# A change to a kernel

A Trainium2 kernel in raw Bass. Each change is traced through the code before it is run; then its result is given, and at the end why.

## The inputs

From the reference program:

~~~python
kernel_name = 'mk_gnn_ffn_d1_gnn_r8_4e9784'
~~~

The reference program's inputs, by name, type and shape:

~~~text
x: float32 [2500, 256]
src: int32 [42500]
dst: int32 [42500]
edge_type_8: int32 [42500]
L0_gnn_W1: float32 [8, 256, 256]
L0_gnn_self_w1: float32 [256, 256]
L0_gnn_b1: float32 [256]
L0_gnn_W2: float32 [8, 256, 256]
L0_gnn_self_w2: float32 [256, 256]
L0_gnn_b2: float32 [256]
L0_ffn_Wr: float32 [256, 8]
L0_ffn_br: float32 [8]
L0_ffn_W1: float32 [8, 256, 512]
L0_ffn_b1: float32 [8, 512]
L0_ffn_W2: float32 [8, 512, 256]
L0_ffn_b2: float32 [8, 256]
L0_ffn_gamma: float32 [256]
L0_ffn_beta: float32 [256]
~~~

## The kernel

This version passes the check below. Parts that the changes do not touch are left out, as marked.

~~~python
from contextlib import ExitStack
import numpy as np
import concourse.bass as bass
from concourse import mybir
F32 = mybir.dt.float32
I32 = mybir.dt.int32
F16 = mybir.dt.float16
U32 = mybir.dt.uint32
ALU = mybir.AluOpType
ACT = mybir.ActivationFunctionType
AX = mybir.AxisListType
DVE_ENGINE = mybir.EngineType.DVE
P = 128
N, D, R, E = 2500, 256, 8, 42500
F, NE = 512, 8
LN_EPS = 1e-5
CAPACITY = float(-(-N * 5 // (4 * NE)))
EC = 128
NCH = -(-E // EC)
CFULL = E // EC
CLAST = E - CFULL * EC
ROWS = -(-NCH // P)
CTAIL = NCH - (ROWS - 1) * P
NEWTON = [1.0, -0.5, 0.0625, -0.5 * 0.0625 ** 3]
RSQRT_N = 10
# ... lines 26 to 49 stand in the diff
RSQRT_MAGIC = float(0x5F3759DF)
KT = D // P
FT = F // P
FH = F // 2
WSCALE = 64.0
# ... lines 55 to 62 stand in the diff
    lnx = nc.dram_tensor("lnx", [N, D], F32, kind="Internal").ap()
    h1 = nc.dram_tensor("h1", [N, D], F32, kind="Internal").ap()
    table = [lnx, h1]
    ctx = ExitStack()
    with ctx:
        def sb(name, shape, dt=F32):
# ... lines 69 to 80 stand in the diff
        edge_i = ring[:, 0:3 * ROWS * P].bitcast(I32).rearrange("p (a j e) -> p a j e", a=3, j=ROWS)
        stage = sb("stage", [P, KT * R, TN])
        edge_f = stage[:, :, :].rearrange("p k n -> p (k n)")[:, 0:3 * ROWS * P].rearrange(
            "p (a j e) -> p a j e", a=3, j=ROWS)
        selfT = sb("selfT", [P, KT, TN])
        xft32 = sb("xft32", [P, KT, TN])
        keyT = sb("keyT", [P, NCH])
        idx = sb("idx", [P, NCH], I32)
        idx_slot = sb("idx_slot", [P, 2 * GR], I32)
        base_row = sb("base_row", [1, ROWS * P], I32)
        ident = sb("ident", [P, P])
        pattern = sb("pattern", [P, SC])
# ... lines 93 to 104 left out
        x_in = [sem(f"x_in{i}") for i in range(3)]
        consts = sem("consts")
        consts_v = sem("consts_v")
# ... lines 108 to 113 left out
        ln_stat = sem("ln_stat")
        pro = sem("pro")
# ... lines 116 to 123 left out
        lnx_out = sem("lnx_out")
        w_in = sem("w_in")
        idx_ready = sem("idx_ready")
        gathered = [sem(f"gathered{i}") for i in range(GR)]
        onehot_ready = sem("onehot_ready")
        chunk_mm = sem("chunk_mm")
        chunk_add = sem("chunk_add")
# ... lines 131 to 171 left out
        o_ready = sem("o_ready")
        o_out = [sem(f"o_out{i}") for i in range(4)]
# ... lines 174 to 190 left out
        ebound_i = small[:, 28:28 + ROWS].bitcast(I32)
# ... lines 192 to 203 left out
        zero = small[:, 126:127].rearrange("p (a b) -> p a b", a=1)
        brow = small[0:1, 96:104]
        sumc = small[:, 104:104 + KT]
        WrT = small[:, 108:108 + KT * NE].rearrange("p (k e) -> p k e", k=KT)
        def x1_view(t, m):
# ... lines 209 to 221 stand in the diff
        hid = carve(2 * 2 * FT * FG).bitcast(F16).rearrange("p (b k s n) -> p b k s n", b=2, k=2 * FT, s=2)
        flat = bulk[:, :, :].rearrange("p t d -> p (t d)")
        w1e = flat[:, 0:2 * KT * F].rearrange("p (e k f) -> p e k f", e=2, k=KT)
        w2e = flat[:, 2 * KT * F:2 * KT * F + 2 * FT * D].rearrange("p (e k d) -> p e k d", e=2, k=FT)
        g32 = [ring[:, i * FG:(i + 1) * FG] for i in range(HR)]
        gam = carve(D)
        b1rows = carve(P)
# ... lines 229 to 235 stand in the diff
        ln_var = ln_cols[:, 9 * NT:10 * NT]
        ln_tmp = ln_cols[:, 10 * NT:11 * NT]
        ln_shift = ln_cols[:, 11 * NT:12 * NT]
        fin_stats = keyT[:, 0:18].rearrange("p (t s) -> p t s", s=6)
        fin_mv = keyT[:, 18:24].rearrange("p (t s) -> p t s", s=2)
        fin_cols = keyT[:, 24:33].rearrange("p (k t) -> p k t", t=3)
        def general(eng, L, chunk, windows=()):
# ... lines 243 to 273 left out
            return eng.scalar_tensor_tensor(out=y, in0=t, scalar=3.0 / (a * a), in1=y, op0=ALU.subtract, op1=ALU.mult)
        XB = [(0, 7), (7, 14), (14, NT)]
# ... lines 276 to 286 stand in the diff
            full = (ROWS - 1) * P * EC
            for a, lst in enumerate(lists):
                eng.dma_start(edge_i[:, a, 0:ROWS - 1, :],
                              lst[0:full].rearrange("(j p e) -> p j e", p=P, e=EC)).then_inc(edges_in[a], 16)
            eng.wait_ge(edge_clear, 1)
            for a, lst in enumerate(lists):
                eng.dma_start(edge_i[0:CTAIL - 1, a, ROWS - 1, :],
                              lst[full:CFULL * EC].rearrange("(p e) -> p e", e=EC)).then_inc(edges_in[a], 16)
                if a == 0:
                    eng.dma_start(edge_i[CTAIL - 1:CTAIL, a, ROWS - 1, :],
                                  lst[E - EC:E].rearrange("(p e) -> p e", p=1)).then_inc(edges_in[a], 16)
                else:
                    eng.dma_start(edge_i[CTAIL - 1:CTAIL, a, ROWS - 1, EC - CLAST:EC],
                                  lst[E - CLAST:E].rearrange("(p e) -> p e", p=1)).then_inc(edges_in[a], 16)
                if a == 1:
# ... lines 302 to 313 stand in the diff
                eng.dma_start(gbias[:, :], gB[L].rearrange("(a d) -> a d", a=1)).then_inc(w_in, 16)
            def load_rows(L, t, m):
                T = L * NT + t
                eng.wait_ge(self_turned, T + 1)
                eng.dma_start(selfrow[0:m, :], table[L][bass.ds(TN * t, m), :]).then_inc(self_in, 16)
                if L == 1:
                    eng.wait_ge(x1_ready, t + 1)
                    eng.dma_start(resid[0:m, :], x[bass.ds(TN * t, m), :]).then_inc(resid_in, 16)
            def store_h(t, m):
                eng.wait_ge(h_ready, t + 2)
                eng.dma_start(h1[bass.ds(TN * t, m), :], hout[0:m, :]).then_inc(h_out, 16)
# ... lines 325 to 331 stand in the diff
                load_weights(L)
                load_rows(L, 0, TN)
                with eng.Fori(0, NT - 2) as t:
# ... lines 335 to 344 stand in the diff
            eng.dma_start(gam, gamma.rearrange("(a d) -> a d", a=1).to_broadcast([P, D])).then_inc(ffn_const_in, 16)
            eng.wait_ge(route, ROUTE_TOP)
# ... lines 347 to 355 left out
            for k, e in enumerate(ex_i):
                eng.dma_start(w2e[:, k, :, :],
                              W2[bass.ds(e, 1), :, :].rearrange("a (k p) d -> p (a k) d", p=P)).then_inc(expert_rest, 16)
                eng.dma_start(b2rows[:, k, :], b2[bass.ds(e, 1), :].to_broadcast([P, D])).then_inc(expert_rest, 16)
            with eng.Fori(0, FGROUPS) as q:
# ... lines 361 to 370 stand in the diff
                n[0] += 1
                ins.then_inc(checks, 1)
                eng.wait_ge(checks, n[0])
# ... lines 374 to 378 left out
            step(eng.tensor_scalar(emax, emax, float(WIN - 1), 0.0, ALU.subtract, ALU.max))
            step(eng.tensor_tensor(emax, emax, ebound, ALU.add))
            for j in range(ROWS):
                m = P if j < ROWS - 1 else CTAIL
                ins = eng.tensor_tensor(echk[0:m, j:j + 1], emax[0:m, j:j + 1], eupper[0:m, j:j + 1], ALU.add)
            step(ins)
            for j in range(1, ROWS):
                step(eng.tensor_tensor(echk[:, 0:1], echk[:, 0:1], echk[:, j:j + 1], ALU.add))
            eng.sem_inc(check_ready, 1)
        @block.gpsimd
# ... lines 389 to 397 stand in the diff
                              base=0, pattern=[[-1, P]], channel_multiplier=1).then_inc(consts, 1)
            for a in range(3):
# ... lines 400 to 403 left out
            for j in range(ROWS):
                eng.tensor_scalar(edge_f[:, 0, j, :], edge_f[:, 0, j, :], emin[:, j:j + 1], float(R),
                                  ALU.subtract, ALU.mult).then_inc(keys, 1)
            eng.wait_ge(keys, ROWS)
# ... lines 408 to 411 left out
            with eng.If(bad == 0):
                for L in range(2):
                    def gather(g, j):
                        s = j % GR
                        eng.wait_ge(idx_ready, L * NHALF + 2 * g + j // GR + 1)
                        eng.wait_ge(chunk_mm, MM_CREDIT + L * NCH + GC * g + j - GR + 1)
                        eng.sem_inc(passed, 1)
                        eng.indirect_dma_start(out=gath[s], out_offset=None, in_=table[L][:, :],
# ... lines 420 to 426 stand in the diff
                        for j in range(GC):
                            gather(g, j)
                    for j in range(CREST):
                        gather(NG, j)
# ... lines 431 to 437 stand in the diff
                        eng.wait_ge(gen_mm[s], PASSES * c + 1)
                        eng.tensor_copy(idx_slot[:, 0:1], idx[:, bass.ds(c0 + c, 1)]).then_inc(gen_idx, 1)
                        eng.wait_ge(gen_idx, L * NCH + c0 + c + 1)
# ... lines 441 to 445 left out
            def add_beta(t, m):
                x1 = x1_view(t, m)
                eng.wait_ge(xf_ready, t + 1)
                eng.sem_inc(passed, 1)
                eng.tensor_tensor(x1, x1, bet[0:m, :].rearrange("p (a b) -> p a b", a=4), ALU.add).then_inc(beta_added, 1)
# ... lines 451 to 457 stand in the diff
                    eng.tensor_tensor(hid[:, buf, k, 1, 0:m], g32[k % HR][:, 0:m], hid[:, buf, k, 0, 0:m],
                                      ALU.subtract).then_inc(low_ready, 1)
            lows(0, 0, FG)
# ... lines 461 to 472 stand in the diff
                eng.wait_ge(ln_stat, b + 1)
                for t in range(t0, min(t1, XACT)):
                    m = TN
                    ins = eng.activation(bulk[0:m, t, :], bulk[0:m, t, :], ACT.Identity, bias=ln_shift[0:m, t:t + 1],
                                         scale=ln_rs[0:m, t:t + 1])
                ins.then_inc(ln_ready, 1)
            def turn_self(L, t, m):
                T = L * NT + t
                eng.wait_ge(self_turned, T + 2)
                eng.wait_ge(lin_done, T + 1)
                eng.activation(selfT[:, :, 0:m], ptr[:, 0:KT * m].rearrange("p (k n) -> p k n", k=KT),
                               ACT.Copy).then_inc(selfT_ready, 1)
            def stage_tile(L, t, m):
                T = L * NT + t
                eng.wait_ge(lin_done, T + 1)
                for h in range(KT):
                    eng.activation(stage[:, h * R:(h + 1) * R, 0:m], agg[:, h, :, bass.ds(TN * t, m)],
                                   ACT.Copy).then_inc(staged, 1)
            def relu_rows(t, m):
                eng.wait_ge(lin_done, t + 2)
                eng.wait_ge(h_out, 16 * t + 16)
                eng.activation(hout[0:m, :], plin[0:m, 0:D], ACT.Relu).then_inc(h_ready, 1)
            def keep_xfT(t, m):
                eng.wait_ge(xf_turned, t + 2)
                eng.wait_ge(xfT_ready, t + 1)
                for h in range(KT):
                    eng.activation(xft32[:, h, 0:m], pxf[:, h * TN:h * TN + m], ACT.Identity,
                                   accum_out=colsum[:, h, bass.ds(t, 1)])
                for h in range(KT):
                    ins = eng.activation(xfT[h][:, bass.ds(t, 1), 0, 0:m].rearrange("p a n -> p (a n)"),
                                         pxf[:, h * TN:h * TN + m], ACT.Copy)
                ins.then_inc(xf_high, 1)
            def clear_columns(t, tiles):
                eng.activation(agg[:, :, :, bass.ds(TN * t, TN * tiles)].rearrange("p h r n -> p (h r) n"),
                               zero.to_broadcast([P, KT * R, TN * tiles]), ACT.Copy).then_inc(cleared, 1)
            def copy_indices(L, half, c0, cols):
                eng.wait_ge(chunk_mm, MM_CREDIT + L * NCH + c0 - GR)
                eng.activation(idx_slot[:, half * GR:half * GR + cols], idx[:, bass.ds(c0, cols)],
                               ACT.Copy).then_inc(idx_ready, 1)
            eng.wait_ge(edges_ready, 1)
# ... lines 513 to 522 stand in the diff
                        if clear:
                            clear_columns(g + AHEAD, 1)
                        if first:
                            clear_columns(0, AHEAD)
                        if L == 1 and end is not None:
                            keep_xfT(end, TN)
                        if copies:
                            copy_indices(L, 1, GC * g + GC + GR, copies[1])
                        if L == 0 and lin is not None:
                            relu_rows(lin, TN)
                    if L == 1:
                        eng.wait_ge(chunk_mm, MM_CREDIT + NCH)
# ... lines 535 to 558 stand in the diff
                    def tile(t, m):
                        turn_self(L, t, m)
                        stage_tile(L, t, m)
                        if L == 0:
                            relu_rows(t, m)
                        else:
# ... lines 565 to 571 stand in the diff
            eng.activation(ex, lg, ACT.Exp, accum_out=rsum).then_inc(route_act, 1)
# ... lines 573 to 575 left out
            eng.activation(r1, zero[0:1, :, 0], ACT.Gelu).then_inc(route_act, 1)
            for b in range(4):
                e, cols = b // 2, slice(b % 2 * FH, (b % 2 + 1) * FH)
                eng.wait_ge(expert_in[b], 16)
                eng.activation(w1s[:, e, 0, :, cols], w1e[:, e, :, cols], ACT.Copy, scale=WSCALE).then_inc(w1_ready[b], 1)
            eng.wait_ge(b1_ready, 1)
            def gelu(q, buf, m):
                for k in range(2 * FT):
                    eng.wait_ge(up_done, 2 * FT * q + k + 1)
                    eng.wait_ge(low_ready, 2 * FT * q + k + 1)
                    eng.activation(g32[k % HR][:, 0:m], pchunk[k % SR][:, 0:m], ACT.Gelu, bias=b1T[:, k:k + 1],
                                   scale=1.0 / WSCALE).then_inc(gelu_done, 1)
                    eng.wait_ge(gelu_done, SR + 2 * FT * q + k + 1)
                    eng.activation(hid[:, buf, k, 0, 0:m], g32[k % HR][:, 0:m], ACT.Copy).then_inc(high_ready, 1)
            gelu(0, 0, FG)
# ... lines 591 to 597 stand in the diff
            eng.wait_ge(rows_ready, 1)
            blocks = [(a, j) for a in range(2) for j in range(ROWS)]
            for n, (a, j) in enumerate(blocks):
                m = P if j < ROWS - 1 else CTAIL
# ... lines 602 to 604 left out
            for j in range(ROWS):
# ... lines 606 to 611 left out
            def turn_self(L, t, m):
                T = L * NT + t
                eng.wait_ge(self_in, 16 * T + 16)
                eng.wait_ge(selfT_ready, T + 1)
                for h in range(KT):
                    ins = eng.transpose(ptr[:, h * m:(h + 1) * m], selfrow[0:m, h * P:(h + 1) * P], ident[0:m, 0:m])
                ins.then_inc(self_turned, 1)
            def products(L, t, m, k0, k1):
                T = L * NT + t
                for k in range(k0, k1):
                    if k == 0:
                        if L == 0:
                            eng.wait_ge(h_ready, t + 1)
                        else:
                            eng.wait_ge(h_ready, NT + 1)
                            eng.wait_ge(tail, TAIL_N * t + 1)
                        eng.matmul(plin[0:m, 0:D], ones[0:1, 0:m], gbias[0:1, :], start=True, stop=False)
                    elif k <= KT:
                        if k == 1:
                            eng.wait_ge(selfT_ready, T + 2)
                        eng.matmul(plin[0:m, 0:D], selfT[:, k - 1, 0:m], W[:, KT * R + k - 1, :], start=False, stop=False)
                    else:
                        h, r = (k - KT - 1) // R, (k - KT - 1) % R
                        if r == 0:
                            eng.wait_ge(staged, KT * T + h + 1)
                        ins = eng.matmul(plin[0:m, 0:D], stage[:, h * R + r, 0:m], W[:, KT * r + h, :],
                                         start=False, stop=(k == KT * (R + 1)))
                        if k == KT * (R + 1):
                            ins.then_inc(lin_done, 1)
            STEPS = KT * (R + 1) + 1
            def turn_xf(t, m):
                eng.wait_ge(xf_ready, t + 1)
                eng.wait_ge(xfT_ready, t + 1)
                for h in range(KT):
                    ins = eng.transpose(pxf[:, h * TN:h * TN + m], hout[0:m, h * P:(h + 1) * P], ident[0:m, 0:m])
                ins.then_inc(xf_turned, 1)
            with eng.If(bad == 0):
                for L in range(2):
                    def chunk(g, j):
                        s = j % GR
                        first = j // GR + 1 + L * slot_uses(s)
                        eng.wait_ge(gathered[s], 16 * (2 * g + first))
                        eng.wait_ge(onehot_ready, L * NCH + GC * g + j + 1)
                        eng.wait_ge(chunk_add, L * NCH + GC * g + j + 1)
                        for h in range(KT):
# ... lines 657 to 688 stand in the diff
                        eng.wait_ge(gen_in, 16 * (L * NCH + c0 + c) + 16)
                        eng.sem_inc(passed_p, 1)
                        with eng.Fori(0, PASSES) as k:
# ... lines 692 to 699 left out
                    def tile(t, m):
                        turn_self(L, t, m)
                        products(L, t, m, 0, STEPS)
                        if L == 1:
# ... lines 704 to 710 stand in the diff
                ins = eng.matmul(pmisc[0:1, 0:NE], sumc[:, k:k + 1], WrT[:, k, :], start=(k == 0), stop=(k == KT - 1))
# ... lines 712 to 715 left out
            def up(q, m, first=False):
                for k in range(2 * FT):
                    e, f = k // FT, k % FT
                    if first and f % 2 == 0:
                        eng.wait_ge(w1_ready[k // 2], 2)
                    eng.wait_ge(gelu_done, 2 * FT * q + k + 1)
# ... lines 722 to 728 stand in the diff
                            n += 1
                    ins.then_inc(up_done, 1)
                    if first and k == 0:
                        eng.wait_ge(b1_in, 32)
                        eng.transpose(ptr[:, 0:2 * FT], b1rows[0:2 * FT, :], ident[0:2 * FT, 0:2 * FT]).then_inc(b1_turned, 1)
            def down(q, buf, tiles):
                for i, mt in enumerate(tiles):
                    eng.wait_ge(y_read, 4 * q + i + 1)
                    for k in range(2 * FT):
                        if i == 0:
                            eng.wait_ge(low_ready, HR + 2 * FT * q + k + 1)
                        for sh, sw in ((0, 0), (0, 1), (1, 0)):
                            ins = eng.matmul(ybank[i][0:mt, 0:D], hid[:, buf, k, sh, i * TN:i * TN + mt],
                                             w2s[:, k // FT, sw, k % FT, :],
                                             start=(k == 0 and sh == 0 and sw == 0),
                                             stop=(k == 2 * FT - 1 and sh == 1))
                    ins.then_inc(down_done, 1)
            eng.wait_ge(xfT_ready, NT + 1)
            up(0, FG, first=True)
            eng.wait_ge(w2_ready, 1)
            with eng.Fori(0, (FGROUPS - 1) // 2) as u:
                up(2 * u + 1, FG)
# ... lines 751 to 759 stand in the diff
            eng.memset(edge_i[:, 2, ROWS - 1, :], 0)
            eng.memset(edge_i[:, 1, ROWS - 1, :], int(INVALID)).then_inc(edge_clear, 1)
# ... lines 762 to 766 left out
            eng.sem_inc(chunk_add, ADD_CREDIT)
# ... lines 768 to 776 left out
            def step(ins):
                count[0] += 1
                ins.then_inc(pro, 1)
                eng.wait_ge(pro, count[0])
# ... lines 781 to 786 left out
            eng.wait_ge(consts, 5)
            step(eng.tensor_scalar(ebound_i, ebound_i, GC.bit_length() - 1, None, ALU.arith_shift_right))
            step(eng.tensor_scalar(eupper_i, eupper_i, GC.bit_length() - 1, None, ALU.arith_shift_right))
            step(eng.tensor_scalar(ebound, ebound_i, float(TN), None, ALU.mult))
            step(eng.tensor_scalar(eupper, eupper_i, float(TN), float(AHEAD * TN - WIN), ALU.mult, ALU.add))
# ... lines 792 to 798 stand in the diff
                t0, t1 = XB[b]
# ... lines 800 to 806 left out
                for t in range(t0, t1):
                    ins = eng.bn_aggr(ln_mv[0:rows(t), t, :], ln_stats[0:rows(t), t, :])
                step_and(ins)
                rsqrt_steps(eng, step_and, ln_rs[0:TN, t0:t1], ln_var[0:TN, t0:t1], ln_mv[0:TN, t0:t1, 1],
                            ln_tmp[0:TN, t0:t1])
                assert not rest
                eng.scalar_tensor_tensor(out=ln_shift[0:TN, t0:t1], in0=ln_mv[0:TN, t0:t1, 0], scalar=-1.0,
                                         in1=ln_rs[0:TN, t0:t1], op0=ALU.mult, op1=ALU.mult).then_inc(ln_stat, 1)
            eng.wait_ge(x_in[0], 16)
            for t in range(*XB[0]):
# ... lines 817 to 823 stand in the diff
                eng.wait_ge(ln_stats_in, XB[b + 1][1] - XB[1][0])
            scale(2)
            eng.wait_ge(ln_stat, 3)
            for t in range(XACT, NT):
                ins = eng.tensor_scalar(bulk[0:rows(t), t, :], bulk[0:rows(t), t, :], ln_rs[0:rows(t), t:t + 1],
                                        ln_shift[0:rows(t), t:t + 1], ALU.mult, ALU.add)
            ins.then_inc(ln_ready_v, 1)
            blocks = [(a, j) for a in range(2) for j in range(ROWS)]
            for n, (a, j) in enumerate(blocks):
                m = P if j < ROWS - 1 else CTAIL
# ... lines 834 to 843 left out
            def tile_tail(t, m, part):
                def after(k):
                    eng.wait_ge(tail, TAIL_N * (t + 1) + k)
                if part == 0:
                    eng.wait_ge(lin_done, NT + t + 2)
                    eng.wait_ge(resid_in, 16 * t + 16)
                    eng.tensor_tensor(resid[0:m, :], plin[0:m, 0:D], resid[0:m, :], ALU.add).then_inc(tail, 1)
                elif part == 1:
                    after(1)
                    eng.bn_stats(stats[0:m, :], resid[0:m, :]).then_inc(tail, 1)
# ... lines 854 to 857 left out
                elif part < 3 + RSQRT_N:
                    after(part)
                    rsqrt_step(eng, part - 3, m).then_inc(tail, 1)
                    if part == 3:
                        eng.tensor_copy(x1_view(t, m), resid[0:m, :].rearrange("p (a b) -> p a b", a=4)).then_inc(x1_ready, 1)
# ... lines 863 to 868 left out
                else:
                    after(part)
                    eng.tensor_copy(xf_view(t, m), hout[0:m, :].rearrange("p (a b) -> p a b", a=4)).then_inc(xf_ready, 1)
            def split_xfT(t, m):
                eng.wait_ge(xf_high, t + 1)
                for h in range(KT):
                    to = xfT[h][:, bass.ds(t, 1), :, 0:m]
                    ins = eng.tensor_tensor(to[:, :, 1, :].rearrange("p a n -> p (a n)"), xft32[:, h, 0:m],
                                            to[:, :, 0, :].rearrange("p a n -> p (a n)"), ALU.subtract)
                ins.then_inc(xfT_ready, 1)
            with eng.If(bad == 0):
                for L in range(2):
# ... lines 881 to 883 left out
                    def group(g, chunks, clears, end=None):
                        _, base = nc.values_load_multi_w_load_instructions(
# ... lines 886 to 888 left out
                        eng.wait_ge(cleared, L * (NT - AHEAD + 1) + clears)
                        part = 0
                        for j in range(chunks):
# ... lines 892 to 895 left out
                            eng.wait_ge(chunk_add, ADD_CREDIT + c)
                            to = agg[:, :, :, bass.ds(base[j], WIN)]
                            eng.tensor_tensor(to, to, pchunk[j % SR][:, 0:KT * SC].rearrange(
                                "p (h r n) -> p h r n", h=KT, r=R), ALU.add).then_inc(chunk_add, 1)
                            if L == 1 and end is not None:
                                for _ in range(2):
                                    if part < TAIL_PARTS:
                                        tile_tail(end, TN, part)
                                    part += 1
                                if j == 12:
                                    split_xfT(end, TN)
                    for j in range(SR - 1):
# ... lines 908 to 923 stand in the diff
                eng.wait_ge(cleared, 1)
                eng.wait_ge(ln_ready, len(XB))
                eng.wait_ge(ln_ready_v, 1)
                eng.memset(agg[:, :, :, :], 0.0).then_inc(gen_clear, 1)
                eng.wait_ge(gen_clear, 1)
                for L in range(2):
                    def chunk(s, c0, c):
# ... lines 931 to 935 left out
                        with eng.Fori(0, PASSES) as k:
# ... lines 937 to 941 left out
                            base = eng.value_load(base_now, min_val=0, max_val=BASE_MAX)
# ... lines 943 to 946 left out
                            to = agg[:, :, :, bass.ds(base, WIN)]
                            eng.tensor_tensor(to, to, pchunk[0][:, 0:KT * SC].rearrange(
                                "p (h r n) -> p h r n", h=KT, r=R), ALU.add).then_inc(gen_add[s], 1)
                            eng.tensor_scalar(key_now, key_now, float(WIN * R), None,
                                              ALU.subtract).then_inc(gen_key[s], 1)
                            eng.tensor_scalar(base_now, base_now, float(WIN), float(BASE_MAX), ALU.add,
                                              ALU.min).then_inc(gen_win[s], 1)
                    general(eng, L, chunk, windows=(gen_key, gen_win))
                    if L == 0:
                        eng.wait_ge(staged, KT * NT)
# ... lines 957 to 970 stand in the diff
                ins.then_inc(route, 1)
                eng.wait_ge(route, n[0])
            def mark(want):
                assert n[0] == want, (n[0], want)
# ... lines 975 to 981 stand in the diff
            step(eng.tensor_reduce(r1, lg, AX.X, ALU.max))
# ... lines 983 to 986 left out
            step(eng.tensor_scalar(lg, ex, r2, CAPACITY / N, ALU.mult, ALU.min))
# ... lines 988 to 1003 left out
            for b in range(4):
                e, cols = b // 2, slice(b % 2 * FH, (b % 2 + 1) * FH)
                eng.wait_ge(w1_ready[b], 1)
                eng.scalar_tensor_tensor(out=w1s[:, e, 1, :, cols], in0=w1e[:, e, :, cols], scalar=WSCALE,
                                         in1=w1s[:, e, 0, :, cols], op0=ALU.mult, op1=ALU.subtract).then_inc(w1_ready[b], 1)
# ... lines 1009 to 1021 left out
            def add_bias(t, m):
                eng.scalar_tensor_tensor(out=xf_view(t, m), in0=b2w[0:m, :].rearrange("p (a b) -> p a b", a=4),
                                         scalar=1.0 / WSCALE, in1=xf_view(t, m), op0=ALU.mult,
# ... lines 1025 to 1035 stand in the diff
                    return ap.rearrange("p (a b) -> p a b", a=4)
                y, v, t = (fin_cols[0:TN, k, 0:len(tiles)] for k in range(3))
                n = [0]
                def step(ins):
                    n[0] += 1
                    ins.then_inc(fin, 1)
                    eng.wait_ge(fin, FIN_N * (2 * q + tiles[0] // 2) + n[0])
                for k, i in enumerate(tiles):
                    eng.wait_ge(down_done, 4 * q + i + 1)
                    eng.wait_ge(o_out[i % 4], 16 * (q + i // 4) + 16)
# ... lines 1046 to 1052 left out
                for k, i in enumerate(tiles):
                    ins = eng.bn_aggr(fin_mv[0:rows(i), k, :], fin_stats[0:rows(i), k, :])
                step(ins)
                rsqrt_steps(eng, step, y, v, fin_mv[0:TN, 0:len(tiles), 1], t)
                for k, i in enumerate(tiles):
                    ins = eng.scalar_tensor_tensor(out=z(i), in0=z(i), scalar=fin_mv[0:rows(i), k, 0:1],
                                                   in1=gam[0:rows(i), :], op0=ALU.subtract, op1=ALU.mult)
                step(ins)
                for k, i in enumerate(tiles):
                    eng.scalar_tensor_tensor(out=in_parts(z(i)), in0=in_parts(z(i)), scalar=y[0:rows(i), k:k + 1],
# ... lines 1063 to 1076 stand in the diff
ROUTE_TOP = 10
ROUTE_DIFF = 12
# ... lines 1079 to 1098 left out
~~~

## The check

Each version is built for the chip and then run in the instruction-level simulator with its race detector on. The run must end, and the outputs must be finite and agree with the reference within bounds. A version can fail by a data race, a semaphore race, a deadlock, NaN or inf, wrong values, a read of memory that it has not written, or a refusal by the build. The simulator fills memory that was never written with NaN and refuses most reads of bytes that still belong to an earlier tile.

## Change 1, to the kernel above

~~~diff
--- before.py
+++ after.py
@@ -26,24 +26,24 @@
 TAIL_N = 4 + RSQRT_N
 TAIL_PARTS = 5 + RSQRT_N
 RSQRT_STEPS = 12
-TN = 120
-NT = -(-N // TN)
-TLAST = N - (NT - 1) * TN
-NPAD = NT * TN
+TN = 125
+NT = N // TN
+assert NT * TN == N
 WIN = 12
 SC = R * WIN
+NCOL = N + WIN
 GC = 16
 NG = NCH // GC
 CREST = NCH - NG * GC
 AHEAD = 3
-LEAD = 4
-LEAD_END = 2
+LAG = 2
+LIN = 3
 GR = 8
 SR = 4
 NHALF = 2 * NG + 2
 PASSES = -(-N // WIN)
 GEN_PARTS = [(0, NCH // 2), (NCH // 2, NCH)]
-BASE_MAX = NPAD - WIN
+BASE_MAX = NCOL - WIN
 MM_CREDIT = 16
 ADD_CREDIT = SR
 INVALID = 65536.0
@@ -55,8 +55,9 @@
 FG = 4 * TN
 HR = 4
 FGROUPS = N // FG
-def ready_chunks(t, lead=LEAD):
-    return GC * (t + 1) + lead
+assert FGROUPS * FG == N and FGROUPS % 2 == 1
+def ready_chunks(t):
+    return GC * (t + LAG)
 def slot_uses(slot):
     return (NCH - slot + GR - 1) // GR
 def program(nc, x, src, dst, etype, gW, gS, gB, Wr, br, W1, b1, W2, b2, gamma, beta, out):
@@ -69,12 +70,12 @@
             return ctx.enter_context(nc.sbuf_tensor(name, shape, dt))
         def sem(name):
             return ctx.enter_context(nc.semaphore(name))
-        agg = sb("agg", [P, KT, R, NPAD])
-        bulk = sb("bulk", [P, NT, D])
+        agg = sb("agg", [P, KT, R, NCOL])
+        bulk = sb("bulk", [P, KT * (R + 1) + 3, D])
         W = bulk[:, 0:KT * (R + 1), :]
-        hout = bulk[:, 18, :]
-        resid = bulk[:, 19, :]
-        selfrow = bulk[:, 20, :]
+        hout = bulk[:, KT * (R + 1), :]
+        resid = bulk[:, KT * (R + 1) + 1, :]
+        selfrow = bulk[:, KT * (R + 1) + 2, :]
         ring = sb("ring", [P, GR * D + SR * SC])
         gath = [ring[:, i * D:(i + 1) * D] for i in range(GR)]
         onehot = [ring[:, GR * D + i * SC:GR * D + (i + 1) * SC] for i in range(SR)]
@@ -209,13 +210,13 @@
             return agg[0:m, 0, 0:4, bass.ds(TN * t, 64)]
         def xf_view(t, m):
             return agg[0:m, 0, 4:8, bass.ds(TN * t, 64)]
-        xfT = [agg[:, 1, h, :].bitcast(F16).rearrange("p (t s n) -> p t s n", s=2, n=TN) for h in range(KT)]
+        xfT = [agg[:, 1, h, 0:N].bitcast(F16).rearrange("p (t s n) -> p t s n", s=2, n=TN) for h in range(KT)]
         late = agg[:, 1, KT:R, :].rearrange("p r n -> p (r n)")
         at = 0
         def carve(cols):
             nonlocal at
             at += cols
-            assert at <= (R - KT) * NPAD
+            assert at <= (R - KT) * NCOL
             return late[:, at - cols:at]
         w1s = carve(2 * KT * F).bitcast(F16).rearrange("p (e s k f) -> p e s k f", e=2, s=2, k=KT)
         w2s = carve(2 * FT * D).bitcast(F16).rearrange("p (e s k d) -> p e s k d", e=2, s=2, k=FT)
@@ -229,7 +230,7 @@
         b2rows = carve(2 * D).rearrange("p (e d) -> p e d", e=2)
         b2w = carve(D)
         zrow = [carve(D) for _ in range(4)]
-        ln_cols = agg[:, KT - 1, R - 1, NPAD - 12 * NT:]
+        ln_cols = agg[:, KT - 1, R - 1, NCOL - 12 * NT:]
         ln_stats = ln_cols[:, 0:6 * NT].rearrange("p (t s) -> p t s", s=6)
         ln_mv = ln_cols[:, 6 * NT:8 * NT].rearrange("p (t s) -> p t s", s=2)
         ln_rs = ln_cols[:, 8 * NT:9 * NT]
@@ -276,11 +277,8 @@
         XACT = 17
         def load_x(eng, b):
             t0, t1 = XB[b]
-            tf = min(t1, NT - 1)
-            eng.dma_start(bulk[0:TN, t0:tf, :],
-                          x[t0 * TN:tf * TN, :].rearrange("(t p) d -> p t d", p=TN)).then_inc(x_in[b], 16)
-            if t1 == NT:
-                eng.dma_start(bulk[0:TLAST, NT - 1, :], x[(NT - 1) * TN:N, :]).then_inc(x_in[b], 16)
+            eng.dma_start(bulk[0:TN, t0:t1, :],
+                          x[t0 * TN:t1 * TN, :].rearrange("(t p) d -> p t d", p=TN)).then_inc(x_in[b], 16)
         @block.sync
         def _(eng):
             lists = (dst, etype, src)
@@ -302,12 +300,10 @@
                     load_x(eng, 2)
             for b, (t0, t1) in enumerate(XB):
                 eng.wait_ge(ln_ready, b + 1)
-                tf = min(t1, NT - 1)
                 if t1 == NT:
                     eng.wait_ge(ln_ready_v, 1)
-                eng.dma_start(lnx[t0 * TN:tf * TN, :].rearrange("(t p) d -> p t d", p=TN),
-                              bulk[0:TN, t0:tf, :]).then_inc(lnx_out, 16)
-            eng.dma_start(lnx[(NT - 1) * TN:N, :], bulk[0:TLAST, NT - 1, :]).then_inc(lnx_out, 16)
+                eng.dma_start(lnx[t0 * TN:t1 * TN, :].rearrange("(t p) d -> p t d", p=TN),
+                              bulk[0:TN, t0:t1, :]).then_inc(lnx_out, 16)
             def load_weights(L):
                 eng.dma_start(W[:, 0:KT * R, :], gW[L].rearrange("r (h p) o -> p (r h) o", p=P)).then_inc(w_in, 16)
                 eng.dma_start(W[:, KT * R:, :], gS[L].rearrange("(h p) o -> p h o", p=P)).then_inc(w_in, 16)
@@ -325,7 +321,7 @@
             eng.dma_start(bet, beta.rearrange("(a d) -> a d", a=1).to_broadcast([P, D])).then_inc(beta_in, 16)
             for L in range(2):
                 if L == 0:
-                    eng.wait_ge(lnx_out, 64)
+                    eng.wait_ge(lnx_out, 48)
                 else:
                     eng.wait_ge(h_out, 16 * NT + 16)
                     eng.wait_ge(lin_done, NT + 1)
@@ -335,10 +331,10 @@
                     load_rows(L, t + 1, TN)
                     if L == 0:
                         store_h(t, TN)
-                load_rows(L, NT - 1, TLAST)
+                load_rows(L, NT - 1, TN)
                 if L == 0:
                     store_h(NT - 2, TN)
-                    store_h(NT - 1, TLAST)
+                    store_h(NT - 1, TN)
             eng.dma_start(WrT, Wr.rearrange("(k p) e -> p k e", p=P)).then_inc(ffn_const_in, 16)
             eng.dma_start(brow, br.rearrange("(a e) -> a e", a=1)).then_inc(ffn_const_in, 16)
             eng.wait_ge(lin_done, 2 * NT + 1)
@@ -361,10 +357,8 @@
                 for i in range(4):
                     eng.wait_ge(o_ready, 4 * q + i + 1)
                     eng.dma_start(out[bass.ds(TN * (4 * q + i), TN), :], zrow[i][0:TN, :]).then_inc(o_out[i], 16)
-            eng.wait_ge(o_ready, NT)
-            eng.dma_start(out[(NT - 1) * TN:N, :], zrow[0][0:TLAST, :]).then_inc(o_out[0], 16)
             for i in range(4):
-                eng.wait_ge(o_out[i], 16 * (FGROUPS + (i == 0)) + 16)
+                eng.wait_ge(o_out[i], 16 * FGROUPS + 16)
         def order_check(eng):
             n = [0]
             def step(ins):
@@ -389,9 +383,7 @@
         def _(eng):
             eng.memset(ident[:, :], 0.0).then_inc(consts, 1)
             eng.iota(pattern_i[:, :], pattern=[[1, R], [R, WIN]], base=0, channel_multiplier=0).then_inc(consts, 1)
-            eng.iota(ebound_i[:, 0:ROWS - 1], pattern=[[P, ROWS - 1]], base=-LEAD, channel_multiplier=1)
-            eng.iota(ebound_i[:, ROWS - 1:], pattern=[[P, 1]], base=(ROWS - 1) * P - LEAD_END,
-                     channel_multiplier=1).then_inc(consts, 1)
+            eng.iota(ebound_i[:, :], pattern=[[P, ROWS]], base=-GC * (LAG - 1), channel_multiplier=1).then_inc(consts, 1)
             eng.iota(eupper_i[:, :], pattern=[[P, ROWS]], base=0, channel_multiplier=1).then_inc(consts, 1)
             eng.wait_ge(consts, 1)
             eng.affine_select(out=ident[:, :], in_=ident[:, :], compare_op=ALU.not_equal, fill=1.0,
@@ -420,7 +412,7 @@
                                                in_offset=bass.IndirectOffsetOnAxis(
                                                    ap=idx_slot[:, j:j + 1], axis=0)).then_inc(gathered[s], 16)
                     if L == 0:
-                        eng.wait_ge(lnx_out, 64)
+                        eng.wait_ge(lnx_out, 48)
                     else:
                         eng.wait_ge(h_out, 16 * NT + 16)
                     with eng.Fori(0, NG) as g:
@@ -431,7 +423,7 @@
             with eng.Else():
                 for L in range(2):
                     if L == 0:
-                        eng.wait_ge(lnx_out, 64)
+                        eng.wait_ge(lnx_out, 48)
                     else:
                         eng.wait_ge(h_out, 16 * NT + 16)
                     def chunk(s, c0, c):
@@ -451,7 +443,7 @@
             eng.wait_ge(beta_in, 16)
             with eng.Fori(0, NT - 1) as t:
                 add_beta(t, TN)
-            add_beta(NT - 1, TLAST)
+            add_beta(NT - 1, TN)
             def lows(q, buf, m):
                 for k in range(2 * FT):
                     eng.wait_ge(high_ready, 2 * FT * q + k + 1)
@@ -461,12 +453,13 @@
             with eng.Fori(0, (FGROUPS - 1) // 2) as u:
                 lows(2 * u + 1, 1, FG)
                 lows(2 * u + 2, 0, FG)
-            lows(FGROUPS, 1, TLAST)
         @block.scalar
         def _(eng):
             load_x(eng, 0)
             load_x(eng, 1)
             eng.wait_ge(consts_v, 1)
+            eng.activation(agg[:, :, :, N:NCOL].rearrange("p h r n -> p (h r) n"),
+                           zero.to_broadcast([P, KT * R, WIN]), ACT.Copy)
             eng.activation(agg[:, :, :, 0:AHEAD * TN].rearrange("p h r n -> p (h r) n"),
                            zero.to_broadcast([P, KT * R, AHEAD * TN]), ACT.Copy).then_inc(cleared, 1)
             for b, (t0, t1) in enumerate(XB):
@@ -513,10 +506,10 @@
             bad = eng.value_load(order_bad, min_val=0, max_val=1)
             with eng.If(bad == 0):
                 for L in range(2):
-                    def group(g, lin=None, end=None, clear=False, copies=(GR, GR), first=False, lead=LEAD):
+                    def group(g, lin=None, end=None, clear=False, copies=(GR, GR), first=False):
                         if lin is not None:
                             turn_self(L, lin, TN)
-                            eng.wait_ge(chunk_add, ADD_CREDIT + L * NCH + ready_chunks(lin, lead))
+                            eng.wait_ge(chunk_add, ADD_CREDIT + L * NCH + ready_chunks(lin))
                             stage_tile(L, lin, TN)
                         if copies:
                             copy_indices(L, 0, GC * g + GC, copies[0])
@@ -535,24 +528,25 @@
                     copy_indices(L, 0, 0, GR)
                     copy_indices(L, 1, GR, GR)
                     group(0, clear=True)
-                    group(1, lin=0, clear=True)
-                    with eng.Fori(2, NT - AHEAD) as g:
-                        group(g, lin=g - 1, end=g - 2, clear=True)
+                    group(1, clear=True)
+                    group(2, lin=0, clear=True)
+                    with eng.Fori(3, NT - AHEAD) as g:
+                        group(g, lin=g - LAG, end=g - LAG - 1, clear=True)
                     for g in range(NT - AHEAD, NG - 1):
-                        group(g, lin=g - 1, end=g - 2)
-                    group(NG - 1, lin=NG - 2, end=NG - 3, copies=(GR, CREST - GR))
-                    group(NG, lin=NT - 2, end=NT - 3, copies=None, first=(L == 0), lead=LEAD_END)
+                        group(g, lin=g - LAG, end=g - LAG - 1)
+                    group(NG - 1, lin=NT - 3, end=NT - 4, copies=(GR, CREST - GR))
+                    group(NG, lin=NT - 2, end=NT - 3, copies=None, first=(L == 0))
                     if L == 1:
-                        turn_self(L, NT - 1, TLAST)
+                        turn_self(L, NT - 1, TN)
                         eng.wait_ge(chunk_add, ADD_CREDIT + L * NCH + NCH)
-                        stage_tile(L, NT - 1, TLAST)
+                        stage_tile(L, NT - 1, TN)
                         keep_xfT(NT - 2, TN)
-                        keep_xfT(NT - 1, TLAST)
+                        keep_xfT(NT - 1, TN)
                     else:
-                        turn_self(L, NT - 1, TLAST)
+                        turn_self(L, NT - 1, TN)
                         eng.wait_ge(chunk_add, ADD_CREDIT + L * NCH + NCH)
-                        stage_tile(L, NT - 1, TLAST)
-                        relu_rows(NT - 1, TLAST)
+                        stage_tile(L, NT - 1, TN)
+                        relu_rows(NT - 1, TN)
             with eng.Else():
                 for L in range(2):
                     eng.wait_ge(gen_add[2 * L + 1], PASSES * (NCH - GEN_PARTS[1][0]) + 1)
@@ -565,7 +559,7 @@
                             keep_xfT(t, m)
                     with eng.Fori(0, NT - 1) as t:
                         tile(t, TN)
-                    tile(NT - 1, TLAST)
+                    tile(NT - 1, TN)
             eng.wait_ge(route, ROUTE_LOGITS)
             eng.activation(ex, lg, ACT.Exp, accum_out=rsum).then_inc(route_act, 1)
             eng.wait_ge(route, ROUTE_SCALED)
@@ -591,7 +585,6 @@
             with eng.Fori(0, (FGROUPS - 1) // 2) as u:
                 gelu(2 * u + 1, 1, FG)
                 gelu(2 * u + 2, 0, FG)
-            gelu(FGROUPS, 1, TLAST)
         @block.tensor
         def _(eng):
             eng.wait_ge(consts, 5)
@@ -657,32 +650,33 @@
                             ins = eng.matmul(pchunk[j % SR][:, h * SC:(h + 1) * SC], gath[s][:, h * P:(h + 1) * P],
                                              onehot[j % SR], start=True, stop=True)
                         ins.then_inc(chunk_mm, 1)
-                    def group(g, chunks, lin=None, end=None, lead=LEAD):
+                    def group(g, chunks, lin=None, end=None):
                         for j in range(chunks):
                             chunk(g, j)
                             if j == 10 and L == 1 and end is not None:
                                 turn_xf(end, TN)
                             if lin is None:
                                 continue
-                            if j == 2:
+                            if j == 0:
                                 turn_self(L, lin, TN)
-                            if j == lead + 1:
+                            if j == LIN - 1:
                                 products(L, lin, TN, 0, KT + 1)
-                            if j >= lead + 2:
-                                done, left = j - lead - 2, chunks - lead - 2
+                            if j >= LIN:
+                                done, left = j - LIN, chunks - LIN
                                 products(L, lin, TN, KT + 1 + KT * R * done // left, KT + 1 + KT * R * (done + 1) // left)
                     eng.wait_ge(chunk_add, ADD_CREDIT + L * NCH)
                     group(0, GC)
+                    group(1, GC)
                     eng.wait_ge(w_in, 48 * (L + 1))
-                    group(1, GC, lin=0)
-                    with eng.Fori(2, NG) as g:
-                        group(g, GC, lin=g - 1, end=g - 2)
-                    group(NG, CREST, lin=NT - 2, end=NT - 3, lead=LEAD_END)
-                    turn_self(L, NT - 1, TLAST)
-                    products(L, NT - 1, TLAST, 0, STEPS)
+                    group(2, GC, lin=0)
+                    with eng.Fori(3, NG) as g:
+                        group(g, GC, lin=g - LAG, end=g - LAG - 1)
+                    group(NG, CREST, lin=NT - 2, end=NT - 3)
+                    turn_self(L, NT - 1, TN)
+                    products(L, NT - 1, TN, 0, STEPS)
                     if L == 1:
                         turn_xf(NT - 2, TN)
-                        turn_xf(NT - 1, TLAST)
+                        turn_xf(NT - 1, TN)
             with eng.Else():
                 for L in range(2):
                     def chunk(s, c0, c):
@@ -704,7 +698,7 @@
                             turn_xf(t, m)
                     with eng.Fori(0, NT - 1) as t:
                         tile(t, TN)
-                    tile(NT - 1, TLAST)
+                    tile(NT - 1, TN)
             eng.wait_ge(ffn_const_in, 48)
             eng.wait_ge(route, ROUTE_SUMS)
             for k in range(KT):
@@ -722,7 +716,7 @@
                     n = 0
                     for sw, sx in ((0, 0), (0, 1), (1, 0)):
                         for i in range(KT):
-                            tiles, cols = (4, TN) if m == FG else (1, m)
+                            tiles, cols = 4, TN
                             ins = eng.matmul(pchunk[k % SR][:, 0:m].rearrange("p (t n) -> p t n", t=tiles),
                                              w1s[:, e, sw, i, f * P:(f + 1) * P],
                                              xfT[i][:, bass.ds(4 * q, tiles), sx, 0:cols], start=(n == 0), stop=(n == 5))
@@ -751,9 +745,7 @@
                 down(2 * u, 0, [TN] * 4)
                 up(2 * u + 2, FG)
                 down(2 * u + 1, 1, [TN] * 4)
-            up(FGROUPS, TLAST)
             down(FGROUPS - 1, 0, [TN] * 4)
-            down(FGROUPS, 1, [TLAST])
         @block.vector
         def _(eng):
             eng.memset(edge_i[:, 0, ROWS - 1, :], 0)
@@ -792,7 +784,7 @@
             step(eng.tensor_copy(pattern[:, :], pattern_i[:, :]))
             eng.wait_ge(consts_v, 4)
             def rows(t):
-                return TN if t < NT - 1 else TLAST
+                return TN if t < NT - 1 else TN
             def stats_of(t):
                 return eng.bn_stats(ln_stats[0:rows(t), t, :], bulk[0:rows(t), t, :])
             def scale(b, meanwhile=()):
@@ -817,7 +809,7 @@
                 ins = stats_of(t)
             step(ins)
             for b in range(2):
-                eng.wait_ge(x_in[b + 1], 16 * (b + 1))
+                eng.wait_ge(x_in[b + 1], 16)
                 scale(b, meanwhile=[lambda t=t: stats_of(t).then_inc(ln_stats_in, 1) for t in range(*XB[b + 1])])
                 if b == 0:
                     bases()
@@ -908,16 +900,17 @@
                         one_hot(0, j)
                     group(0, GC, 1)
                     group(1, GC, 2)
-                    with eng.Fori(2, NT - AHEAD) as g:
-                        group(g, GC, g + 1, end=g - 2)
+                    group(2, GC, 3)
+                    with eng.Fori(3, NT - AHEAD) as g:
+                        group(g, GC, g + 1, end=g - LAG - 1)
                     for g in range(NT - AHEAD, NG):
-                        group(g, GC, NT - AHEAD + 1, end=g - 2)
+                        group(g, GC, NT - AHEAD + 1, end=g - LAG - 1)
                     group(NG, CREST, NT - AHEAD + 1, end=NT - 3)
                     if L == 1:
                         for part in range(TAIL_PARTS):
                             tile_tail(NT - 2, TN, part)
                         for part in range(TAIL_PARTS):
-                            tile_tail(NT - 1, TLAST, part)
+                            tile_tail(NT - 1, TN, part)
                             if part == TAIL_PARTS // 2:
                                 split_xfT(NT - 2, TN)
             with eng.Else():
@@ -957,14 +950,14 @@
                         eng.memset(agg[:, :, :, :], 0.0).then_inc(gen_clear, 1)
                         eng.wait_ge(gen_clear, 2)
                     else:
-                        def tile(t, m):
+                        def tile(t, m, last):
                             for part in range(TAIL_PARTS):
                                 tile_tail(t, m, part)
-                            if m == TN:
+                            if not last:
                                 split_xfT(t, m)
                         with eng.Fori(0, NT - 1) as t:
-                            tile(t, TN)
-                        tile(NT - 1, TLAST)
+                            tile(t, TN, False)
+                        tile(NT - 1, TN, True)
             n = [0]
             def step(ins):
                 n[0] += 1
@@ -975,7 +968,7 @@
             eng.wait_ge(xf_high, NT)
             step(eng.tensor_reduce(sumc, colsum[:, :, :], AX.X, ALU.add))
             mark(ROUTE_SUMS)
-            split_xfT(NT - 1, TLAST)
+            split_xfT(NT - 1, TN)
             eng.wait_ge(ffn_const_in, 48)
             eng.wait_ge(route_pe, 1)
             step(eng.scalar_tensor_tensor(out=lg, in0=pmisc[0:1, 0:NE], scalar=1.0 / N, in1=brow, op0=ALU.mult, op1=ALU.add))
@@ -1025,11 +1018,11 @@
                                          op1=ALU.add).then_inc(bias_added, 1)
             with eng.Fori(0, NT - 1) as t:
                 add_bias(t, TN)
-            add_bias(NT - 1, TLAST)
+            add_bias(NT - 1, TN)
             ybank = [plin, ptr, pxf, pmisc]
             def finish(q, tiles):
                 def rows(i):
-                    return TN if i < 4 else TLAST
+                    return TN if i < 4 else TN
                 def z(i):
                     return zrow[i % 4][0:rows(i), :]
                 def in_parts(ap):
@@ -1063,14 +1056,11 @@
                                              in1=x1_view(4 * q + i, rows(i)), op0=ALU.mult, op1=ALU.add).then_inc(o_ready, 1)
                 assert n[0] == FIN_N
             FIN_N = 3 + RSQRT_STEPS
-            step(eng.memset(fin_mv[:, 2, :], 1.0))
             eng.wait_ge(beta_added, NT)
             eng.wait_ge(bias_added, NT)
-            with eng.Fori(0, FGROUPS - 1) as q:
+            with eng.Fori(0, FGROUPS) as q:
                 finish(q, (0, 1))
                 finish(q, (2, 3))
-            finish(FGROUPS - 1, (0, 1))
-            finish(FGROUPS - 1, (2, 3, 4))
 ROUTE_SUMS = 1
 ROUTE_LOGITS = 4
 ROUTE_SCALED = 8
~~~

### Trace

1. The diff in order.
   - Constants: TN 120→125, NT 21→20, no short tile. NPAD=2520 becomes NCOL=2512. LEAD and LEAD_END become LAG=2 and LIN=3.
   - `ready_chunks`: now GC*(t+2).
   - `agg`, `xfT`, `carve`: new widths; `bulk` is written anew but stays 21 rows of D. `ln_cols`: agg[:,1,7,2272:2512].
   - `load_x`, lnx stores, `lnx_out` 64→48, `x_in` waits, and `load_rows`/`store_h` last tile.
   - Output stores: tail store removed, final `o_out` wait changed.
   - gpsimd: one `ebound_i` iota, last `lows` removed.
   - scalar: new unsignalled clear of agg[:,:,:,2500:2512]; group schedule lagged; last `gelu` removed.
   - tensor: group schedule, `up` tiles, last `up`/`down` removed.
   - vector: `rows`, groups, `tile`, `split_xfT`, `finish`, removed `fin_mv` memset.

2. Constants. E=42500 gives NCH=333, NG=20, CREST=13. N/TN=20 exactly. FG=500 and FGROUPS=5, odd, so both asserts hold. One 500-column fp32 output is 2000 bytes, inside the 2 KiB bank. `g32` needs 4*500=2000 columns; `ring` has 2048+384=2432. `edge_f` needs 3*3*128=1152 of the 2000 in `stage`.

3. Does `carve` still fit? Printed pieces: w1s 2048, w2s 2048, hid 8000, gam 256, b1rows 128, b2rows 512, b2w 256, zrow 1024, totalling 14272. The limit is 6*2512=15072, so another 256-column row would fit. `xfT` uses 2500 fp32 columns = 5000 halves = 20*2*125, which closes its rearrange. SBUF growth of `stage`, `selfT` and `xft32` is 20 columns of 5 floats, 400 bytes, against 512 saved in `agg`.

4. DMA counts. Each `XB` block now makes one load, so `x_in[b]` reaches 16 for b=0,1,2, matching `eng.wait_ge(x_in[b + 1], 16)`. lnx has three stores, 48, matching all printed waits. The output loop stores 5*4=20 tiles; `16 * FGROUPS + 16` fits one store per slot per group, the +16 being the same credit that `16 * (q + i // 4) + 16` uses.

5. The `consts` count: two iotas, of which the second incremented, became one that increments. memset, pattern, ebound, eupper and affine_select still make 5.

6. Does a tile get staged before all its edges are added? `ebound_i` is (c-16)>>4, times 125: group g must start at node 125(g-1) or later. Tile g-2 ends at 125(g-1)-1, and staging waits for 16*((g-2)+2)=16g chunks. For g=2, 32 chunks stage tile 0; g=10, 160 stage tile 8; g=20, 320 stage tile 18. The last tile waits for all 333. At an average of 17 edges per node, group 20 begins near node 2409, above 2375, so the fast path is plausible.

7. Clears. Groups 0..16 clear tiles 3..19: 17 increments, plus the initial one, 18 = NT-AHEAD+1. DVE `clears` run 1,2,3, then g+1 to 17, then 18. L=1 adds 18 and finds the `first` clear as its 19th. Counts agree.

8. Can the lagged schedule deadlock? In PE group g, `turn_self` comes at j=0, products 0..2 at j=2, and staged products start at j=3. ACT stages on 16g adds, all from chunks issued earlier. For L=1, products of tile g-2 need `TAIL_N * t + 1`, the first tail part of tile g-3, which DVE does at j=0 of group g after that tile's `lin_done` from group g-1. Fifteen tail parts at two per chunk end at j=7, before `turn_xf` at j=10. Group 20 has 13 chunks, enough for j=12. No cycle appears.

9. FFN tail. u=0,1 covers up 1..4, and down 0..3 inside the loop; `down(4,0)` follows. gelu, lows and finish each cover q=0..4. The removed `fin_mv` memset served only a third tile slot; two slots over 125 rows are written now.

10. The new clear. ACT executes `eng.wait_ge(consts_v, 1)`, then writes `agg[:, :, :, N:NCOL]`, columns 2500..2511 of every h and r on 128 partitions. It has no `then_inc`; the next ACT clear increments `cleared`. Who else writes those bytes? `ln_cols` ends at NCOL with h=1, r=7, so `ln_shift` (offset 220..239) is columns 2492..2511. Its columns for t≥8 lie in the cleared pad.

11. Trips of `scale` on DVE. b=0 writes t=0..6, columns 2492..2498: outside the pad. b=1 writes t=7..13, columns 2499..2505: six overlap. b=2 writes t=14..19, columns 2506..2511: all overlap. In the old layout ACT's early clear touched only columns 0..359, so there was no such meeting.

12. Does anything order the ACT clear before those DVE writes? DVE's printed waits are `consts`, `consts_v`, `x_in`, `pro`, and `ln_stats_in`. The `x_in` loads are issued by ACT before its clear, so their completion says nothing of the clear. `consts_v` runs toward ACT. `ln_stat` runs from DVE to ACT. The printed `cleared` waits on DVE come in `group` and the Else branch, after the prologue; `ln_ready` is waited on by DVE only in Else. Lines 800 to 806 and the body of `bases()` are left out, but no printed line there supplies an edge from ACT. The Trainium skill's overview states that engines are independent and that unsynchronised access to the same memory is a hazard.

13. Would the clear be harmful to values? It is likely early, so `ln_shift` would survive; a late clear would zero the shift for t≥8. The leftover shifts in the pad are finite and no tile reads columns past 2499, so values probably stay right on the usual timing. The pair is nevertheless unordered for a detector.

14. Forecast. Counts, sizes, lag and the FFN tail close. The one fault is the write-write pair between ACT's unsignalled pad clear and DVE's `ln_shift` in blocks 1 and 2, present in the prologue on every path. A wait hidden in the omitted lines is the remaining doubt. A data race is expected first.

Verdict before the run: it fails with a data race (chance of passing: 20 in 100).

### Result

The version failed with a data race.

~~~text
RaceCondition: Single-core race (core 0)
WRITE(agg) without proper synchronization with prior op WRITE(agg) which is Activation instruction #3, but this WRITE is only synchronized with Activation instructions through #0.
Prior Instruction I-991 : ACT Activation wait:S[consts_v]>=1 out=[dt.float32@agg_set+2500:[[40192, 128], [2512, 16], [1, 12]]] in=[dt.float32@small_set+126:[[128, 128], [0, 16], [0, 12]], 0, 1, 0] func=ActivationFunctionType.Copy 
Current Instruction I-4006 : DVE TensorScalarPtr wait:S[pro]>=34 out=[dt.float32@agg_set+40179:[[40192, 125], [1, 7]]] in=[dt.float32@agg_set+40086:[[40192, 125], [2, 7]], -1, dt.float32@agg_set+40119:[[40192, 125], [1, 7]]] op0=AluOpType.mult reverse0=False op1=AluOpType.mult reverse1=False apply_transpose=False is_tensor_scalar_addr=False is_scalar_tensor_tensor=True is_tensor_tensor_scan=False negate_second_output=False  update:S[ln_stat]++1
~~~

## Trying a fix

Steps 10 to 12 found this. I-991 is ACT's clear at column 2500; I-4006 writes `ln_shift` from 40179 = 15*2512+2499, so 2499..2505, six columns shared. Repair can separate them; ending `ln_cols` at N keeps clear and counts, and spares reads of `ln_shift` too.

~~~diff
--- before.py
+++ after.py
@@ -231,5 +231,5 @@
         b2w = carve(D)
         zrow = [carve(D) for _ in range(4)]
-        ln_cols = agg[:, KT - 1, R - 1, NCOL - 12 * NT:]
+        ln_cols = agg[:, KT - 1, R - 1, N - 12 * NT:N]
         ln_stats = ln_cols[:, 0:6 * NT].rearrange("p (t s) -> p t s", s=6)
         ln_mv = ln_cols[:, 6 * NT:8 * NT].rearrange("p (t s) -> p t s", s=2)
~~~

`ln_cols` becomes columns 2260..2499, still 240 wide and now inside tiles 18 and 19, whose clears come in groups 15 and 16. The pad 2500..2511 is then written in the prologue by ACT alone, and the later `cleared` increment covers it before the adds. No count or space total moves. The remaining risk is a second fault in the lagged schedule or the FFN tail, which the run had not reached. Chance of passing: 77 in 100.

The patched version passed the check.

The run confirms that moving the scratch cures the fault: the pad and `ln_cols` no longer share a byte, no wait is added, and the clear, the lag and the tile size all stay; it was not run on a chip. Nothing is given up. Another place to mend is the clear itself, put on ACT after the normalisation and behind waits for `ln_ready` (all three blocks) and `ln_ready_v`, since ACT's own normalisation reads `ln_shift` in the pad and DVE still reads it for the last tiles. Left without an increment of its own, it would have to stand inside the `bad == 0` branch, before a later clear that increments `cleared`: the printed waits before the Else branch's memset of all of `agg` are for the early clear and for the normalisation, and would not order a clear moved in front of the branch. That version was not run.

## Why change 1 failed

The deciding rule, from the overview in the Trainium skill: engines are independent and meet only through semaphores. Before the change the scratch also ended `agg`, but ACT's early clear covered only columns 0 to 359, so the two never met. A chip is exposed too: a clear landing after DVE's write could zero shifts that normalisation then uses. The early issue of the clear makes that order unlikely.

The trace in hindsight. Steps 10 to 12 decided it: the pad bytes, the overlap in block 1 and the missing edge from ACT hold. One detail of step 12 is false: "The `x_in` loads are issued by ACT before its clear". ACT issues blocks 0 and 1; block 2 is issued by the sync engine, through `load_x(eng, 2)`. The conclusion stands, since neither orders the clear.

Steps 12 and 14 left a doubt about omitted lines; the message settles it for this pair. The overlap of block 2 in step 14 is real by arithmetic but is not named by the message; the patched version has neither overlap. Its pass also agrees with the forecast that the lagged schedule and the tail close, in the simulator.

To carry over. When a change adds a clear of a padding range, list every scratch view that shares bytes with it, compute the columns, and look for a semaphore that orders the clear, one way or the other, against each read or write of those bytes by another engine.
